# A change to a kernel

A Trainium2 kernel in Tile for eight cores. Each change is traced through the code before it is run; then its result is given, and at the end why.

## The inputs

From the reference program:

~~~python
kernel_name = 'mk_conv_preact_d1_conv_nchw64_f793cb'
~~~

The reference program's inputs, by name, type and shape, before any split over the cores:

~~~text
x: bfloat16 [8, 64, 224, 224]
L0_conv_W_id: bfloat16 [64, 64, 3, 3]
L0_conv_b_id: bfloat16 [64]
L0_conv_W_dl: bfloat16 [64, 64]
L0_conv_b_dl: bfloat16 [64]
L0_conv_W_al: bfloat16 [64, 64]
L0_conv_b_al: bfloat16 [64]
L0_conv_W1_low: bfloat16 [4, 64]
L0_conv_W2_low: bfloat16 [64, 4]
L0_conv_W_dh: bfloat16 [192, 192]
L0_conv_b_dh: bfloat16 [192]
L0_conv_W_ah: bfloat16 [192, 192]
L0_conv_b_ah: bfloat16 [192]
L0_conv_W1_high: bfloat16 [12, 192]
L0_conv_W2_high: bfloat16 [192, 12]
L0_conv_W_enc: bfloat16 [64, 256, 3, 3]
L0_conv_b_enc: bfloat16 [64]
~~~

## The kernel

This version passes the check below.

~~~python
import numpy as np
import ml_dtypes
import concourse.bass as bass
import concourse.tile as tile
from concourse import mybir
from concourse.libnrt import (
    PhysicalAddress,
    get_dma_mask_from_physical,
    logical_to_physical_core_id,
)
BF = mybir.dt.bfloat16
F32 = mybir.dt.float32
ALU = mybir.AluOpType
ACTF = mybir.ActivationFunctionType
AX = mybir.AxisListType
NC = 8
H = W = 224
C = 64
RS = H // NC
HALF = RS // 2
NK = HALF // 2
GN_N = 2 * H * W
EPS = 1e-5
DEC_LO = [-0.07576571478927333, -0.02963552764599851, 0.49761866763201545, 0.8037387518059161, 0.29785779560527736, -0.09921954357684722, -0.012603967262037833, 0.0322231006040427]
DEC_HI = [-0.0322231006040427, -0.012603967262037833, 0.09921954357684722, 0.29785779560527736, -0.8037387518059161, 0.49761866763201545, 0.02963552764599851, -0.07576571478927333]
MX = [0, 0, 6, 0, 0, 1, 1, 4, 5, 1, 3, 0, 0, 0, 3, 2]
MY = [0, 1, 0, 5, 2, 0, 2, 0, 0, 6, 0, 4, 6, 3, 5, 2]
def input_shard_spec():
    return {}
def _dilate(f, d):
    g = np.zeros((len(f) - 1) * d + 1)
    g[::d] = f
    return g
def _tables():
    base = np.convolve(_dilate(DEC_LO, 1), _dilate(DEC_LO, 2))
    gL = np.convolve(base, _dilate(DEC_LO, 4))
    gH = np.convolve(base, _dilate(DEC_HI, 4))
    n = H
    circ = {}
    for name, g in (("L", gL), ("H", gH)):
        m = np.zeros((n, n))
        for k, v in enumerate(g):
            m[np.arange(n), (np.arange(n) + k) % n] += v
        circ[name] = m
    def basis(u):
        b = np.cos(np.pi * u * (np.arange(n) + 0.5) / n) / np.sqrt(n)
        return b * np.sqrt(2.0) if u != 0 else b
    bs = np.stack([basis(u * 32) for u in range(7)], axis=1)
    proj = np.concatenate([circ["L"].T @ bs, circ["H"].T @ bs], axis=1)
    f = np.zeros((NC, 80, 2, 2, 74))
    for r in range(NC):
        for q in range(40):
            for par in range(2):
                rel = 2 * q + par if q < 39 else -2 + par
                for g in range(2):
                    dst = f[r, 40 * g + q, par, g]
                    for rho in range(30):
                        k = rel + 1 - rho
                        row = RS * r - 1 + rho
                        if 0 <= k < len(gL) and 0 <= row < H:
                            dst[2 * rho] = gL[k]
                            dst[2 * rho + 1] = gH[k]
                    if 0 <= rel < RS:
                        dst[60:74] = proj[RS * r + rel]
    ind = np.zeros((NC, 10, 4, W))
    for r in range(NC):
        for t, row in enumerate((RS * r, RS * r + 5, RS * r + 5, RS * r + RS - 1)):
            for dy in range(3):
                for dx in range(3):
                    for w in range(W):
                        ind[r, dy * 3 + dx, t, w] = 0 <= row + dy - 1 < H and 0 <= w + dx - 1 < W
            ind[r, 9, t, :] = 1
    hm = np.ones((NC, 128, 2))
    hm[0, :, 0] = 0
    hm[NC - 1, :, 1] = 0
    wf = np.zeros((112, 2, 462))
    for h in range(2):
        rows = slice(112 * h, 112 * h + 112)
        wf[:, h, 0:224] = circ["L"].T[rows]
        wf[:, h, 224:448] = circ["H"].T[rows]
        wf[:, h, 448:462] = proj[rows]
    psum = proj.sum(axis=0)
    d8 = (np.outer(psum, psum) / NC).reshape(2, 7, 2, 7).transpose(0, 2, 1, 3).reshape(196)
    dsum = np.array([bs[:, MX[g]].sum() * bs[:, MY[g]].sum() for g in range(16)])
    mask = np.zeros((49, 256))
    cf = np.zeros((128, 420))
    for o in range(256):
        g = o // 4 if o < 64 else (o - 64) // 12
        mask[MX[g] * 7 + MY[g], o] = 1
        if o < 64:
            cf[o, 384] = dsum[g]
        else:
            cf[(o - 64) % 96, 385 + (o - 64) // 96] = dsum[g]
    cf[:, 0:128] = np.kron(np.eye(64), np.ones((2, 2))) / GN_N
    for i in range(2):
        for c in range(64):
            for j in range(2):
                cf[i * 64 + c, 128 + 128 * i + j * 64 + c] = 1
    cf[:, 387] = 1.0
    gains = {"L": gL.sum(), "H": gH.sum()}
    for half, hh in enumerate("LH"):
        for kt, ww in enumerate("LH"):
            cf[64 * half : 64 * half + 64, 388 + kt] = -gains[hh] * gains[ww]
    for p in range(9):
        cf[p, 390 + p] = 1.0
    for p in range(128):
        cf[p, 400 + p % 2] = 1.0
        cf[p, 402 + p % 4] = 1.0
    cg = np.zeros((64, 452))
    cg[:, 0:196] = d8[None, :]
    cg[0:49, 196:452] = mask
    bf = ml_dtypes.bfloat16
    return dict(
        pf=f.reshape(NC, 80, 296).astype(bf),
        pi=ind.reshape(NC, 10, 896).astype(bf),
        hm=hm.astype(np.float32),
        wf=wf.reshape(112, 924).astype(bf),
        cf=cf.astype(np.float32),
        cg=cg.astype(np.float32),
        cb=np.eye(128).astype(bf),
    )
def kernel(tc, ins, outs):
    nc = tc.nc
    P = {k.replace("L0_conv_", ""): v for k, v in ins.items()}
    x = ins["x"]
    out = outs[0]
    T = _tables()
    dram = {k: nc.inline_tensor(v, name="tab_" + k) for k, v in T.items()}
    groups = [list(range(NC))]
    PE = nc.tensor
    V = nc.vector
    S = nc.scalar
    G = nc.gpsimd
    ET = mybir.EngineType
    from contextlib import ExitStack
    with ExitStack() as es:
        es.enter_context(tc.manual_schedule(engines={ET.PE, ET.Activation, ET.DVE, ET.SP, ET.Pool}))
        cp = es.enter_context(tc.sbuf_pool(name="cp", bufs=1))
        pA = es.enter_context(tc.psum_pool(name="pA", bufs=2))
        pB = es.enter_context(tc.psum_pool(name="pB", bufs=2))
        pC = es.enter_context(tc.psum_pool(name="pC", bufs=2))
        pid = nc.sync.partition_id()
        X = [cp.tile([128, 30, W], BF, name=f"X{p}") for p in range(4)]
        S1 = cp.tile([112, 2, 74, 64], BF, name="S1")
        bands = cp.tile([128, 30, 2, W], BF, name="bands")
        E = cp.tile([128, NK, 448], BF, name="E")
        cfT = cp.tile([128, 420], F32, name="cfT")
        cgT = cp.tile([64, 452], F32, name="cgT")
        cbT = cp.tile([128, 128], BF, name="cbT")
        pfT = cp.tile([128, 296], BF, name="pfT")
        indT = cp.tile([128, 4, W], BF, name="indT")
        hmT = cp.tile([128, 2], F32, name="hmT")
        wfT = cp.tile([112, 924], BF, name="wfT")
        junk = cp.tile([128, 10, W], BF, name="junk")
        x0s = ExitStack()
        x0p = x0s.enter_context(tc.sbuf_pool(name="x0p", bufs=1))
        x0 = x0p.tile([128, 32, 2, W], BF, name="x0")
        WidN = x0p.tile([64, 576], BF, name="WidN")
        WencN = x0p.tile([64, 2304], BF, name="WencN")
        WalN = cp.tile([64, 64], BF, name="WalN")
        WahN = x0p.tile([96, 2, 192], BF, name="WahN")
        WdlN = cp.tile([64, 64], BF, name="WdlN")
        WdhN = x0p.tile([96, 2, 192], BF, name="WdhN")
        W1lN = cp.tile([4, 64], BF, name="W1lN")
        W1hN = cp.tile([12, 192], BF, name="W1hN")
        W2lN = cp.tile([64, 4], BF, name="W2lN")
        W2hN = cp.tile([96, 2, 12], BF, name="W2hN")
        bvec = cp.tile([128, 8], BF, name="bvec")
        Bt = cp.tile([128, 64], BF, name="Bt")
        wz = cp.tile([128, 512], BF, name="wz")
        V.memset(wz[:], 0.0)
        splits = ((0, 9), (9, 15), (15, 24), (24, 32))
        G.dma_start(out=WidN[:], in_=P["W_id"][:, :, :, :].rearrange("o c a b -> o (c a b)"))
        G.dma_start(out=WencN[:], in_=P["W_enc"][:, :, :, :].rearrange("o c a b -> o (c a b)"))
        V.memset(pfT[64:128], 0.0)
        for i, (c0, c1) in enumerate(splits):
            (V if i < 2 else G).memset(x0[64:128, c0:c1].rearrange("p a b c -> p (a b c)").bitcast(F32), 0.0)
        V.memset(Bt[:], 0.0)
        V.memset(bvec[:], 0.0)
        V.memset(indT[:], 0.0)
        ident = cbT
        S.dma_start(out=cbT[:], in_=dram["cb"][:, :])
        pid_a = nc.scalar.partition_id()
        dummy = cp.tile([1, 1], F32, name="dummy")
        xv = x[:, :, :, :].rearrange("b c (r q two) w -> b r q c two w", r=NC, two=2)
        xr = x[:, :, :, :].rearrange("b c (r h) w -> b c r h w", r=NC)
        nb1 = (pid + 1) % NC
        nb7 = (pid + 7) % NC
        def load_rows(p, a, b):
            nc.sync.dma_start(
                out=X[p][:, 1 + a : 1 + b, :],
                in_=xr[2 * p : 2 * p + 2, :, bass.ds(pid, 1), a:b].rearrange("b c o h w -> (b c) (o h) w"),
            )
        def load_halo(p):
            nc.sync.dma_start(
                out=X[p][:, 0:1, :],
                in_=xr[2 * p : 2 * p + 2, :, bass.ds(nb7, 1), 27:28].rearrange("b c o h w -> (b c) (o h) w"),
            )
            nc.sync.dma_start(
                out=X[p][:, 29:30, :],
                in_=xr[2 * p : 2 * p + 2, :, bass.ds(nb1, 1), 0:1].rearrange("b c o h w -> (b c) (o h) w"),
            )
        def load_x0(blk, lo, n, q0, c0, c1, g, eng):
            eng.dma_start(
                out=x0[40 * g + lo : 40 * g + lo + n, c0:c1, :, :],
                in_=xv[0, bass.ds(blk, 1), q0 : q0 + n, 32 * g + c0 : 32 * g + c1].rearrange("o q c t w -> (o q) c t w"),
            )
        def load_x0s(c0, c1, g, eng=nc.sync, p=None):
            p = pid if p is None else p
            load_x0(p, 0, 14, 0, c0, c1, g, eng)
            load_x0((p + 1) % NC, 14, 14, 0, c0, c1, g, eng)
            load_x0((p + 2) % NC, 28, 11, 0, c0, c1, g, eng)
        load_x0s(0, 9, 0)
        load_x0s(0, 9, 1, S, pid_a)
        load_x0(nb7, 39, 1, 13, 0, 32, 0, nc.sync)
        load_x0((pid_a + 7) % NC, 39, 1, 13, 0, 32, 1, S)
        nc.sync.dma_start(out=pfT[0:80, :], in_=dram["pf"][bass.ds(pid, 1), :, :].rearrange("o p e -> (o p) e"))
        S.dma_start(out=WdlN[:], in_=P["W_dl"][:, :])
        S.dma_start(out=WdhN[:], in_=P["W_dh"][:, :].rearrange("(k p) c -> p k c", k=2))
        S.activation(dummy[:], wz[0:1, 0:1], ACTF.Sqrt)
        load_rows(0, 0, 14)
        for g in range(2):
            load_x0s(9, 15, g)
        load_rows(0, 14, 28)
        nc.sync.dma_start(out=cfT[:, 0:128], in_=dram["cf"][:, 0:128])
        for g in range(2):
            load_x0s(15, 24, g)
        for g in range(2):
            load_x0s(24, 32, g)
        nc.sync.dma_start(out=wfT[:], in_=dram["wf"][:, :])
        nc.sync.dma_start(out=cgT[:], in_=dram["cg"][:, :])
        nc.sync.dma_start(out=cfT[:, 128:420], in_=dram["cf"][:, 128:420])
        nc.sync.dma_start(out=hmT[:], in_=dram["hm"][bass.ds(pid, 1), :, :].rearrange("o p e -> (o p) e"))
        load_halo(0)
        nc.sync.dma_start(out=WalN[:], in_=P["W_al"][:, :])
        nc.sync.dma_start(out=WahN[:], in_=P["W_ah"][:, :].rearrange("(k p) c -> p k c", k=2))
        nc.sync.dma_start(out=indT[0:10], in_=dram["pi"][bass.ds(pid, 1), :, :].rearrange("o p (a b) -> (o p) a b", a=4))
        def load_pair(p):
            load_rows(p, 0, 14)
            load_rows(p, 14, 28)
            load_halo(p)
        G.dma_start(out=W1lN[:], in_=P["W1_low"][:, :])
        G.dma_start(out=W1hN[:], in_=P["W1_high"][:, :])
        G.dma_start(out=W2lN[:], in_=P["W2_low"][:, :])
        G.dma_start(out=W2hN[:], in_=P["W2_high"][:, :].rearrange("(k p) c -> p k c", k=2))
        col = lambda nm, a, b: P[nm][a:b].rearrange("(p one) -> p one", one=1)
        G.dma_start(out=bvec[0:64, 1:2], in_=col("b_dl", 0, 64))
        G.dma_start(out=bvec[0:96, 2:3], in_=col("b_dh", 0, 96))
        G.dma_start(out=bvec[0:96, 3:4], in_=col("b_dh", 96, 192))
        G.dma_start(out=bvec[0:64, 0:1], in_=col("b_id", 0, 64))
        G.dma_start(out=bvec[64:128, 0:1], in_=col("b_id", 0, 64))
        G.dma_start(out=bvec[0:64, 4:5], in_=col("b_al", 0, 64))
        G.dma_start(out=bvec[0:96, 5:6], in_=col("b_ah", 0, 96))
        G.dma_start(out=bvec[0:96, 6:7], in_=col("b_ah", 96, 192))
        G.dma_start(out=Bt[9:10, :], in_=P["b_enc"][:].rearrange("(one p) -> one p", one=1))
        Gm = cfT[:, 0:128]
        Rm = [cfT[:, 128:256], cfT[:, 256:384]]
        DCOL = cfT[0:96, 384:387]
        ONE = cfT[:, 387:388]
        NGAIN = cfT[:, 388:390]
        I9 = cfT[0:9, 390:399]
        SEL2 = cfT[:, 400:402]
        SEL4 = cfT[:, 402:406]
        D8 = cgT[:, 0:196]
        MASK = cgT[0:49, 196:452]
        def warm(n):
            for _ in range(n):
                ps = pC.tile([128, 512], F32, name="psWm", tag="c")
                PE.matmul(ps[:], wz[:, 0:128], wz[:], start=True, stop=True)
        W1T = cp.tile([96, 3, 12], BF, name="W1T")
        W2T = cp.tile([12, 3, 96], BF, name="W2T")
        WdT = cp.tile([64, 4, 192], BF, name="WdT")
        Wt = cp.tile([128, 9, 64], BF, name="Wt")
        WencT = x0p.tile([96, 3, 9, 64], BF, name="WencT")
        id2 = cp.tile([128, 64], BF, name="id2")
        bv = cp.tile([128, 8], F32, name="bv")
        bdD = cp.tile([96, 3], F32, name="bdD")
        V.memset(W1T[:], 0.0)
        V.memset(W2T[:], 0.0)
        V.memset(WencT[64:96, 0], 0.0)
        spl = ((0, 5), (5, 9))
        def bank(name, pool=pC, tag="c"):
            return pool.tile([128, 8, 64], F32, name=name, tag=tag)
        def id_transposes(s):
            t0, t1 = spl[s]
            ps = bank("psW")
            for t in range(t0, t1):
                for hh in range(2):
                    PE.matmul(ps[64 * hh : 64 * hh + 64, t - t0, :], WidN[:, t::9], ident[0:64, 0:64], start=True, stop=True)
            S.copy(Wt[:, t0:t1], ps[:, 0 : t1 - t0, :])
        def enc_transposes(blk, s, copy):
            k0, kn = ((0, 64), (64, 96), (160, 96))[blk]
            t0, t1 = spl[s]
            ps = bank("psE", pA, "a")
            for t in range(t0, t1):
                PE.matmul(ps[0:kn, t - t0, :], WencN[:, 9 * k0 + t : 9 * (k0 + kn) : 9], ident[0:64, 0:64], start=True, stop=True)
            return lambda: copy(WencT[0:kn, blk, t0:t1], ps[0:kn, 0 : t1 - t0, :])
        def wd_transposes():
            ps = pC.tile([128, 512], F32, name="psM", tag="c")
            PE.matmul(ps[0:64, 0:64], WdlN[:], ident[0:64, 0:64], start=True, stop=True)
            for k in range(2):
                PE.matmul(ps[0:64, 192 + 96 * k : 288 + 96 * k], WdhN[:, k, 0::3], ident[0:96, 0:96], start=True, stop=True)
            S.copy(WdT[:, 0, 0:64], ps[0:64, 0:64])
            S.copy(WdT[:, 1, :], ps[0:64, 192:384])
            ps = pC.tile([128, 512], F32, name="psM", tag="c")
            for b in range(1, 3):
                for k in range(2):
                    PE.matmul(ps[0:64, 192 * (b - 1) + 96 * k : 192 * (b - 1) + 96 * k + 96], WdhN[:, k, b::3], ident[0:96, 0:96], start=True, stop=True)
            S.copy(WdT[:, 2:4, :], ps[0:64, 0:384].rearrange("p (a b) -> p a b", a=2))
        def mlp_transposes():
            ps = pA.tile([128, 512], F32, name="psM", tag="a")
            PE.matmul(ps[0:64, 0:4], W1lN[:], ident[0:4, 0:4], start=True, stop=True)
            for k in range(2):
                PE.matmul(ps[0:96, 12 + 12 * k : 24 + 12 * k], W1hN[:, 96 * k : 96 * k + 96], ident[0:12, 0:12], start=True, stop=True)
            PE.matmul(ps[0:4, 64:128], W2lN[:], ident[0:64, 0:64], start=True, stop=True)
            for k in range(2):
                PE.matmul(ps[0:12, 128 + 96 * k : 224 + 96 * k], W2hN[:, k, :], ident[0:96, 0:96], start=True, stop=True)
            mlp_ps.append(ps)
        mlp_ps = []
        st = cp.tile([128, 4, 2], F32, name="st")
        sa = cp.tile([128, 4, 2], F32, name="sa")
        bn = cp.tile([128, 4, 14, 6], F32, name="bn")
        mv = cp.tile([128, 4, 3], F32, name="mv")
        def stat_v(p, q):
            V.bn_stats(bn[:, p, q], X[p][:, 1 + 2 * q : 3 + 2 * q, :].rearrange("p a b -> p (a b)"))
        def stat_a(p, na):
            src = X[p][:, 29 - na : 29, :]
            S.activation(junk[:, 0:na], src, ACTF.Square, accum_out=sa[:, p, 1:2])
            S.activation(junk[:, 0:na], src, ACTF.Identity, accum_out=sa[:, p, 0:1])
        def stat_end(p, na):
            nd = RS - na
            V.bn_aggr(mv[:, p, 0:2], bn[:, p, 0 : nd // 2])
            V.scalar_tensor_tensor(mv[:, p, 2:3], mv[:, p, 0:1], mv[:, p, 0:1], mv[:, p, 1:2], ALU.mult, ALU.add)
            if na:
                V.scalar_tensor_tensor(st[:, p, 0:1], mv[:, p, 0:1], float(nd * W), sa[:, p, 0:1], ALU.mult, ALU.add)
                V.scalar_tensor_tensor(st[:, p, 1:2], mv[:, p, 2:3], float(nd * W), sa[:, p, 1:2], ALU.mult, ALU.add)
            else:
                V.tensor_scalar(st[:, p, :], mv[:, p, 0:3:2], float(nd * W), None, ALU.mult)
        def allgather(dst, src):
            with tc.collective(replica_groups=groups, sems=1, shared_outs=[dst]) as cc:
                inc = cc.remote_dma_broadcast_einops(dst, src, remote_sem=cc.sems[0], repeat="R v e -> S (R v) e")
                cc.wait_inc(cc.sems[0], inc, acquire=[dst])
        def exchange(p0, n):
            nv = 2 * n
            ps = pC.tile([128, 512], F32, name="psX", tag="c")
            PE.matmul(ps[0:nv, 0:128], st[:, p0 : p0 + n, :].rearrange("p a b -> p (a b)"), Gm, start=True, stop=True)
            mine = cp.tile([nv, 128], F32, name=f"mine{p0}")
            V.tensor_copy(mine[:], ps[0:nv, 0:128])
            every = cp.tile([8 * nv, 128], F32, name=f"every{p0}")
            allgather(every[:], mine[:])
            return every
        mean = cp.tile([128, 5], F32, name="mean")
        rstd = cp.tile([128, 5], F32, name="rstd")
        sdv = cp.tile([128, 5], F32, name="sdv")
        shift = cp.tile([128, 5], F32, name="shift")
        cbias = cp.tile([128, 2, 4], F32, name="cbias")
        Wc = cp.tile([128, 4, 64], BF, name="Wc")
        edge = cp.tile([128, 4, 4], F32, name="edge")
        oneb = cp.tile([128, 1], BF, name="oneb")
        def affine(ps, cols, n, after=None):
            src = ps[:, 0 : 2 * n].rearrange("p (a b) -> p a b", b=2)
            sc = cp.tile([128, 2, n], F32, name=f"sc{cols.start}")
            dm = mean[:, cols]
            V.tensor_copy(dm, src[:, :, 0])
            V.tensor_tensor(sc[:, 0], dm, dm, ALU.mult)
            V.tensor_tensor(sc[:, 1], src[:, :, 1], sc[:, 0], ALU.subtract)
            V.tensor_scalar(sc[:, 1], sc[:, 1], 0.0, EPS, ALU.max, ALU.add)
            S.activation(sdv[:, cols], sc[:, 1], ACTF.Sqrt)
            if after:
                after()
            V.reciprocal(rstd[:, cols], sdv[:, cols])
            V.scalar_tensor_tensor(shift[:, cols], dm, -1.0, rstd[:, cols], ALU.mult, ALU.mult)
        def fold(p0, n):
            sl = slice(p0, p0 + n)
            ps2 = pC.tile([128, 512], F32, name="psR2", tag="c")
            for i in range(2):
                PE.matmul(ps2[:, 4 * i : 4 * i + n], Rm[i], mean[:, sl], start=True, stop=True)
            V.tensor_scalar(cbias[:, :, sl], ps2[:, 0:8].rearrange("p (a b) -> p a b", a=2)[:, :, 0:n], bv[:, 0:1], None, ALU.add)
        def fold_w(p0, n):
            for p in range(p0, p0 + n):
                V.scalar_tensor_tensor(Wc[:, p, :], id2[:], sdv[:, p : p + 1], Wt[:, 4, :], ALU.mult, ALU.add)
        def norm_halo(p, eng=V):
            for e in range(2):
                V.tensor_tensor(edge[:, p, 2 * e : 2 * e + 1], rstd[:, p : p + 1], hmT[:, e : e + 1], ALU.mult)
                V.tensor_tensor(edge[:, p, 2 * e + 1 : 2 * e + 2], shift[:, p : p + 1], hmT[:, e : e + 1], ALU.mult)
                row = 29 * e
                eng.tensor_scalar(X[p][:, row, :], X[p][:, row, :], edge[:, p, 2 * e : 2 * e + 1], edge[:, p, 2 * e + 1 : 2 * e + 2], ALU.mult, ALU.add)
        def norm(p, a, b, eng=V):
            eng.tensor_scalar(X[p][:, a:b, :], X[p][:, a:b, :], rstd[:, p : p + 1], shift[:, p : p + 1], ALU.mult, ALU.add)
        fv = pfT[:].rearrange("p (a b) -> p a b", a=2)
        S1e = [S1[:, h].rearrange("p k (g c) -> p c g k", g=2) for h in range(2)]
        ev = [0]
        def step1(c0, n, who=(V, S)):
            for h in range(2):
                ps = pB.tile([128, 512], F32, name="ps1", tag=f"b{ev[0] % 2}")
                for ci in range(n):
                    for par in range(2):
                        PE.matmul(
                            ps[0:112, 148 * ci : 148 * ci + 148],
                            x0[:, c0 + ci, par, 112 * h : 112 * h + 112],
                            fv[:, par, :],
                            start=par == 0,
                            stop=par == 1,
                        )
                eng = S.copy if who[h] is S else V.tensor_copy
                eng(S1e[h][:, c0 : c0 + n], ps[0:112, 0 : 148 * n].rearrange("p (c g k) -> p c g k", g=2, k=74))
                ev[0] += 1
        bsh = cp.tile([128, 2, 3], F32, name="bsh")
        scl = cp.tile([128, 3], F32, name="scl")
        def step2(rho, who=(S, S), tag="c"):
            ps = (pC if tag == "c" else pB).tile([128, 512], F32, name="ps2", tag=tag)
            for h in range(2):
                PE.matmul(ps[:, 0:448], S1[:, h, 2 * rho : 2 * rho + 2, :].rearrange("p a b -> p (a b)"), wfT[:, 462 * h : 462 * h + 448], start=h == 0, stop=h == 1)
            e = 1 if rho == 0 else 2 if rho == 29 else 0
            for kt in range(2):
                src = ps[:, 224 * kt : 224 * kt + 224]
                if who[kt] is not S:
                    who[kt].tensor_scalar(bands[:, rho, kt, :], src, scl[:, e : e + 1], bsh[:, kt, e : e + 1], ALU.mult, ALU.add)
                else:
                    S.activation(bands[:, rho, kt, :], src, ACTF.Identity, bias=bsh[:, kt, e : e + 1], scale=scl[:, e : e + 1])
        rng = {0: (slice(1, 224), slice(0, 223)), 1: (slice(0, 224), slice(0, 224)), 2: (slice(0, 223), slice(1, 224))}
        taps = [4, 1, 7, 0, 3, 6, 2, 5, 8]
        Weff = cp.tile([128, 2, 9, 64], BF, name="Weff")
        lk = cp.tile([128, 448], F32, name="lk")
        etaps = [1, 0, 2, 4, 3, 5, 7, 6, 8]
        def enc(k, mid=None):
            ps = pA.tile([128, 2, W], F32, name="psEn", tag="a")
            for n, (kt, t) in enumerate([(kt, t) for kt in range(2) for t in etaps]):
                if n == 9 and mid:
                    mid()
                dy, dx = divmod(t, 3)
                oc, ic = rng[dx]
                for j in range(2):
                    r0 = 14 * j + 2 * k + dy
                    PE.matmul(ps[64 * j : 64 * j + 64, :, oc], Weff[:, kt, t, :], bands[:, r0 : r0 + 2, kt, ic], start=n == 0, stop=False)
            for j in range(2):
                t0 = 0 if (j == 0 and k == 0) else 2 if (j == 1 and k == NK - 1) else 1
                PE.matmul(ps[64 * j : 64 * j + 64], Bt[:], indT[:, t0 : t0 + 2, :], start=False, stop=True)
            pf = ps[:].rearrange("p a b -> p (a b)")
            S.activation(lk[:], pf, ACTF.Copy, scale=0.01)
            V.tensor_tensor(E[:, k, :], pf, lk[:], ALU.max)
        def conv(k, p, pt=None, n0=0, n1=9):
            if pt is None:
                pt = [pB.tile([128, 512], F32, name=f"pt{i}", tag=f"b{i}") for i in range(2)]
            for n, t in list(enumerate(taps))[n0:n1]:
                dy, dx = divmod(t, 3)
                oc, ic = rng[dx]
                for j in range(2):
                    for i in range(2):
                        r0 = 14 * j + 2 * k + dy
                        hs = slice(64 * i, 64 * i + 64)
                        w = Wc[hs, p, :] if t == 4 else Wt[hs, t, :]
                        PE.matmul(
                            pt[i][64 * j : 64 * j + 64, 0:448].rearrange("p (a b) -> p a b", a=2)[:, :, oc],
                            w,
                            X[p][hs, r0 : r0 + 2, ic],
                            start=n == 0,
                            stop=n == 8,
                        )
            return pt
        def evict(k, p, pt, stage, s0, step):
            for i in range(2):
                V.scalar_tensor_tensor(stage[:, s0 + step * i, :], pt[i][:, 0:448], cbias[:, i, p : p + 1], E[:, k, :], ALU.add, ALU.add)
        NA = 4
        NP = (RS - NA) // 2
        warm(10)
        id_transposes(0)
        id_transposes(1)
        warm(3)
        step1(0, 3)
        step1(3, 3)
        step1(6, 3)
        mlp_transposes()
        V.tensor_copy(W1T[0:64, 0, 0:4], mlp_ps[0][0:64, 0:4])
        V.tensor_copy(W1T[:, 1:3, :], mlp_ps[0][0:96, 12:36].rearrange("p (a b) -> p a b", a=2))
        V.tensor_copy(W2T[0:4, 0, 0:64], mlp_ps[0][0:4, 64:128])
        V.tensor_copy(W2T[:, 1:3, :], mlp_ps[0][0:12, 128:320].rearrange("p (a b) -> p a b", a=2))
        wd_transposes()
        for blk in range(2):
            for h in range(2):
                enc_transposes(blk, h, S.copy)()
                warm(1)
        for q in range(7):
            stat_v(0, q)
        step1(9, 3, (S, S))
        step1(12, 3, (S, S))
        stat_a(0, NA)
        for q in range(7, NP):
            stat_v(0, q)
        stat_end(0, NA)
        enc_transposes(2, 0, S.copy)()
        enc_transposes(2, 1, S.copy)()
        warm(5)
        step1(15, 3, (S, S))
        ev0 = exchange(0, 1)
        V.memset(X[1][0:1, 1, 0:2], 0.0)
        load_pair(1)
        step1(18, 3, (S, V))
        step1(21, 3, (S, V))
        V.tensor_copy(bv[:], bvec[:])
        V.tensor_copy(oneb[:], ONE)
        V.tensor_tensor(bdD[:], bv[0:96, 1:4], DCOL, ALU.mult)
        V.tensor_copy(id2[0:64, :], ident[0:64, 0:64])
        V.tensor_copy(id2[64:128, :], ident[64:128, 64:128])
        step1(24, 3, (S, V))
        psd = pC.tile([128, 512], F32, name="psd", tag="c")
        PE.matmul(psd[:, 0:2], ev0[:], SEL2[0:16, :], start=True, stop=True)
        PE.matmul(psd[0:64, 2:4], ev0[:, 0:64], SEL2[0:16, :], start=True, stop=True)
        PE.matmul(psd[64:128, 2:4], ev0[:, 0:64], SEL2[0:16, :], start=True, stop=True)
        src = psd[:, 0:4].rearrange("p (a b) -> p a b", b=2)
        sc = cp.tile([128, 2, 2], F32, name="sc0")
        c5 = slice(0, 5, 4)
        V.tensor_copy(mean[:, c5], src[:, :, 0])
        V.tensor_tensor(sc[:, 0], mean[:, c5], mean[:, c5], ALU.mult)
        V.tensor_tensor(sc[:, 1], src[:, :, 1], sc[:, 0], ALU.subtract)
        V.tensor_scalar(sc[:, 1], sc[:, 1], 0.0, EPS, ALU.max, ALU.add)
        S.activation(sdv[:, c5], sc[:, 1], ACTF.Sqrt)
        step1(27, 3, (S, S))
        step1(30, 2, (S, S))
        m0, a0 = mean[:, 4:5], rstd[:, 4:5]
        V.reciprocal(rstd[:, c5], sdv[:, c5])
        WdS = cp.tile([64, 4, 192], BF, name="WdS")
        nm0 = cp.tile([64, 1], F32, name="nm0")
        V.tensor_scalar(nm0[:], mean[0:64, 4:5], -1.0, None, ALU.mult)
        V.tensor_copy(scl[:, 0:1], a0)
        V.scalar_tensor_tensor(shift[:, 0:1], mean[:, 0:1], -1.0, rstd[:, 0:1], ALU.mult, ALU.mult)
        V.tensor_scalar(WdS[:, 0, 0:64], WdT[:, 0, 0:64], rstd[0:64, 4:5], None, ALU.mult)
        V.tensor_scalar(WdS[:, 1:4, :], WdT[:, 1:4, :], rstd[0:64, 4:5], None, ALU.mult)
        for e in range(2):
            V.tensor_tensor(scl[:, 1 + e : 2 + e], a0, hmT[:, e : e + 1], ALU.mult)
        for kt in range(2):
            V.tensor_scalar(bsh[:, kt, :], scl[:], m0, NGAIN[:, kt : kt + 1], ALU.mult, ALU.mult)
        S.activation(dummy[:], wz[0:1, 0:1], ACTF.Sigmoid)
        norm_halo(0, G)
        norm(0, 1, 4, G)
        norm(0, 14, 18, G)
        psz = pC.tile([128, 512], F32, name="psz", tag="c")
        psz4 = psz[0:64, 0:196].rearrange("p (h a u v) -> p h a u v", h=2, a=2, u=7)
        for hu in range(2):
            for u in range(7):
                for h in range(2):
                    PE.matmul(
                        psz4[:, hu, :, u, :],
                        S1[:, h, 60 + 7 * hu + u, :],
                        wfT[:, 462 * h + 448 : 462 * h + 462],
                        start=h == 0,
                        stop=h == 1,
                    )
        zg = cp.tile([64, 4, 49], BF, name="zg")
        V.scalar_tensor_tensor(zg[:].rearrange("p a b -> p (a b)"), D8, nm0[:], psz[0:64, 0:196], ALU.mult, ALU.add)
        fold_w(0, 1)
        step2(0)
        psp = pA.tile([128, 512], F32, name="psp", tag="a")
        PE.matmul(psp[0:49, 0:64], zg[:, 0, :], WdS[:, 0, 0:64], start=True, stop=True)
        for b in range(3):
            PE.matmul(psp[0:49, 64:256], zg[:, 1 + b, :], WdS[:, 1 + b, :], start=b == 0, stop=b == 2)
        pm = x0p.tile([49, 256], BF, name="pm")
        V.tensor_tensor(pm[:], psp[0:49, 0:256], MASK, ALU.mult)
        step2(1)
        psy = pA.tile([128, 512], F32, name="psy", tag="a")
        PE.matmul(psy[0:1, 0:256], oneb[0:49, :], pm[:], start=True, stop=True)
        ymine = x0p.tile([1, 256], BF, name="ymine")
        V.tensor_copy(ymine[:], psy[0:1, 0:256])
        yall = cp.tile([8, 256], BF, name="yall")
        allgather(yall[:], ymine[:])
        step2(2, (V, V))
        fold(0, 1)
        pt00 = conv(0, 0, None, 0, 1)
        stat_v(1, 0)
        psq = pA.tile([128, 512], F32, name="psq", tag="a")
        for k, o0 in enumerate((0, 64, 160)):
            PE.matmul(psq[0:96, k : k + 1], yall[:, o0 : o0 + 96], oneb[0:8, :], start=True, stop=True)
        yv = cp.tile([96, 3], BF, name="yv")
        V.tensor_tensor(yv[:], psq[0:96, 0:3], bdD[:], ALU.add)
        V.memset(X[2][0:1, 1, 0:2], 0.0)
        load_pair(2)
        load_pair(3)
        conv(0, 0, pt00, 1, 2)
        psh = pA.tile([128, 512], F32, name="psh", tag="a")
        PE.matmul(psh[0:12, 0:1], W1T[:, 0, :], yv[:, 0:1], start=True, stop=True)
        for k in range(2):
            PE.matmul(psh[0:12, 1:2], W1T[:, 1 + k, :], yv[:, 1 + k : 2 + k], start=k == 0, stop=k == 1)
        hid = cp.tile([12, 2], BF, name="hid")
        V.tensor_scalar(hid[:], psh[0:12, 0:2], 0.0, None, ALU.max)
        conv(0, 0, pt00, 2, 3)
        pss = pA.tile([128, 512], F32, name="pss", tag="a")
        PE.matmul(pss[0:96, 0:1], W2T[:, 0, :], hid[:, 0:1], start=True, stop=True)
        for k in range(2):
            PE.matmul(pss[0:96, 1 + k : 2 + k], W2T[:, 1 + k, :], hid[:, 1:2], start=True, stop=True)
        sg = cp.tile([96, 3], F32, name="sg")
        S.activation(sg[:], pss[0:96, 0:3], ACTF.Sigmoid)
        sWl = x0p.tile([64, 64], BF, name="sWl")
        S.activation(sWl[:], WalN[:], ACTF.Copy, scale=sg[0:64, 0:1])
        step2(3)
        sWh = x0p.tile([96, 2, 192], BF, name="sWh")
        sba = x0p.tile([96, 3, 9], BF, name="sba")
        for k in range(2):
            V.tensor_scalar(sWh[:, k], WahN[:, k], sg[:, 1 + k : 2 + k], None, ALU.mult)
        step2(14, (S, S))
        for kt in range(2):
            for s, (t0, t1) in enumerate(spl):
                ps = bank("psF", (pA, pB)[kt], f"b{s}" if kt else "a")
                if kt == 0:
                    PE.matmul(ps[0:64, 0 : t1 - t0, :], sWl[:], WencT[0:64, 0, t0:t1, :], start=True, stop=True)
                    hb = ((64, 1),)
                else:
                    hb = ((0, 0), (64, 2))
                for p0, b in hb:
                    for k in range(2):
                        PE.matmul(ps[p0 : p0 + 64, 0 : t1 - t0, :], sWh[:, k, b::3], WencT[:, 1 + k, t0:t1, :], start=k == 0, stop=k == 1)
                (S.copy if s == 1 else V.tensor_copy)(Weff[:, kt, t0:t1], ps[:, 0 : t1 - t0, :])
        step2(15, (S, S))
        step2(16, (V, V))
        for blk in range(3):
            S.activation(sba[:, blk], bv[0:96, 4 + blk : 5 + blk].to_broadcast([96, 9]), ACTF.Copy, scale=sg[:, blk : blk + 1])
        step2(17, (S, S))
        for a, b in ((4, 7), (18, 22), (7, 10), (22, 25), (10, 14), (25, 29)):
            norm(0, a, b, G)
        conv(0, 0, pt00, 3, 9)
        b9 = x0p.tile([9, 9, 64], F32, name="b9")
        def bias_row():
            for s, (t0, t1) in enumerate(spl):
                ps9 = pC.tile([128, 8, 64], F32, name="ps9", tag="c")
                for blk in range(3):
                    PE.matmul(ps9[0:9, 0 : t1 - t0, :], sba[:, blk, :], WencT[:, blk, t0:t1, :], start=blk == 0, stop=blk == 2)
                V.tensor_tensor(b9[:, t0:t1], ps9[0:9, 0 : t1 - t0, :], I9[:, t0:t1].rearrange("p (a one) -> p a one", one=1).to_broadcast([9, t1 - t0, 64]), ALU.mult)
            with nc.allow_low_precision("bias row"):
                V.tensor_reduce(Bt[0:9, :], b9[:].rearrange("p t o -> p o t"), AX.X, ALU.add)
        pools = {}
        ov = out[:, :, :, :].rearrange("b o (r j k) w -> r j o b (k w)", r=NC, j=2)
        nship = [0]
        def ship(b0, nb, k0, nk, stage):
            land = pools["lnd"].tile([128, 7, 4, 448], BF, name="land")
            if nb * nk == 2:
                parts = [[1, 2, 3, 4, 5], [6, 7]]
            else:
                parts = [[1], [2, 4], [3, 5], [6, 7]]
            part_of = {r: g for g, rs in enumerate(parts) for r in rs}
            with tc.collective(
                replica_groups=groups,
                sems=len(parts),
                shared_outs=[land[:]],
                alternate_barrier_sems=True,
                stream=f"ship{nship[0] % 2}",
            ) as cc:
                nship[0] += 1
                for arm in tc.SwitchCoreId([ET.Pool, ET.SP], n=128):
                    lg = arm.logical
                    r = lg % NC
                    if r == 0:
                        cc.wait_entry_barrier(synchronizes=[land[:]])
                        for j in range(2):
                            hs = slice(64 * j, 64 * j + 64)
                            nc.sync.dma_start(
                                out=ov[0, j, :, b0 : b0 + nb, 448 * k0 : 448 * (k0 + nk)],
                                in_=stage[hs, 0 : nb * nk].rearrange("p (b s) e -> p b (s e)", b=nb),
                            )
                        for g, rs in enumerate(parts):
                            inc = sum(
                                get_dma_mask_from_physical(
                                    logical_to_physical_core_id(q, 0), logical_to_physical_core_id(0, 0)
                                ).bit_count()
                                for q in rs
                            )
                            cc.wait_inc(cc.sems[g], inc, acquire=[land[:, q - 1] for q in rs])
                            if nb * nk == 2:
                                for j in range(2):
                                    for b in range(nb):
                                        nc.sync.dma_start(
                                            out=ov[rs[0] : rs[-1] + 1, j, :, b0 + b, 448 * k0 : 448 * (k0 + nk)].rearrange("r o e -> o r e"),
                                            in_=land[64 * j : 64 * j + 64, rs[0] - 1 : rs[-1], b],
                                        )
                            else:
                                for rr in rs:
                                    for j in range(2):
                                        nc.sync.dma_start(
                                            out=ov[rr, j, :, b0 : b0 + nb, 448 * k0 : 448 * (k0 + nk)],
                                            in_=land[64 * j : 64 * j + 64, rr - 1].rearrange("p (b s) e -> p b (s e)", b=nb),
                                        )
                    else:
                        tgt = PhysicalAddress.from_phys(logical_to_physical_core_id(lg - r, arm.node_id_4), node_id=arm.node_id_4)
                        mask = get_dma_mask_from_physical(arm.pa.phys, tgt.phys)
                        cc.remote_dma(
                            land[:, r - 1, 0 : nb * nk].rearrange("p a e -> p (a e)"),
                            stage[:, 0 : nb * nk].rearrange("p a e -> p (a e)"),
                            remote_sem=cc.sems[part_of[r]],
                            pid=tgt.pnc,
                            routing_id=tgt.rid,
                            dma_engine_mask=mask,
                        )
        def new_stage():
            return pools["stg"].tile([128, 4, 448], BF, name="stage")
        fills = []
        def fill(n):
            for _ in range(min(n, len(fills))):
                fills.pop(0)()
        def rows_of(k):
            return [r for r in (2 * k + 2, 2 * k + 3, 2 * k + 16, 2 * k + 17) if r < 14 or r > 17] if 0 < k < NK else []
        NB = 10
        def add_stats(p):
            for q in range((RS - NB) // 2):
                fills.append(lambda q=q: stat_v(p, q))
            fills.append(lambda: stat_end(p, NB))
        def add_norm(p):
            fills.append(lambda: norm_halo(p))
            for a in range(1, 29, 7):
                fills.append(lambda a=a: norm(p, a, a + 7))
        evs = {}
        def take(p0, n):
            psr = pC.tile([128, 512], F32, name="psr", tag="c")
            sel = SEL2[0:16, :] if n == 1 else SEL4[0:32, :]
            PE.matmul(psr[:, 0 : 2 * n], evs[p0][:], sel, start=True, stop=True)
            affine(psr, slice(p0, p0 + n), n)
            fold_w(p0, n)
        def put(p0, n):
            evs[p0] = exchange(p0, n)
        def unit(k, p, stage, s0, step, n1=4, n2=4, pt=None):
            pt = pt or conv(k, p)
            fill(n1)
            evict(k, p, pt, stage, s0, step)
            fill(n2)
        dummy_sqrt = lambda: S.activation(dummy[:], wz[0:1, 0:1], ACTF.Sqrt)
        def mid0():
            bias_row()
            stat_a(1, NB)
            for q in range(1, (RS - NB) // 2):
                stat_v(1, q)
            stat_end(1, NB)
        def woven(k, p, rows, who=(S, S)):
            pt = conv(k, p, None, 0, 2)
            for i, rho in enumerate(rows):
                step2(rho, who)
                conv(k, p, pt, 2 + 2 * i, min(9, 4 + 2 * i))
            conv(k, p, pt, 2 + 2 * len(rows), 9)
            return pt
        enc(0, mid0)
        x0s.close()
        pools["stg"] = es.enter_context(tc.sbuf_pool(name="stg", bufs=3))
        pools["lnd"] = es.enter_context(tc.sbuf_pool(name="lnd", bufs=2))
        stageA = new_stage()
        put(1, 1)
        dummy_sqrt()
        evict(0, 0, pt00, stageA, 0, 1)
        ship(0, 2, 0, 1, stageA)
        fill(99)
        add_stats(2)
        pt = woven(1, 0, (4, 5, 18, 19))
        fill(3)
        take(1, 1)
        norm_halo(1)
        for a in (1, 15):
            norm(1, a, a + 14)
        enc(1)
        stat_a(2, NB)
        fold(1, 1)
        stageB = new_stage()
        evict(1, 0, pt, stageB, 0, 1)
        ship(0, 2, 1, 1, stageB)
        stageC = new_stage()
        unit(0, 1, stageC, 0, 2, 0, 2)
        unit(1, 1, stageC, 1, 2, 0, 99)
        ship(2, 2, 0, 2, stageC)
        add_stats(3)
        def inner(k, n, mid=None, late=None):
            rows = rows_of(k)
            pt = woven(k, 0, rows)
            if mid:
                mid()
            fill(n)
            enc(k)
            if late:
                late()
            stage = new_stage()
            evict(k, 0, pt, stage, 0, 1)
            unit(k, 1, stage, 2, 1, n // 2, n)
            ship(0, 4, k, 1, stage)
        def outer(p, k):
            stage = new_stage()
            unit(k, p, stage, 0, 2, 2, 2)
            unit(k + 1, p, stage, 1, 2, 2, 2)
            ship(2 * p, 2, k, 2, stage)
        inner(2, 4, lambda: put(2, 1), lambda: stat_a(3, NB))
        def mid3():
            fill(99)
            take(2, 1)
            add_norm(2)
            fill(99)
            put(3, 1)
        inner(3, 0, mid3, lambda: fold(2, 1))
        outer(2, 0)
        outer(2, 2)
        take(3, 1)
        add_norm(3)
        inner(4, 0, lambda: fill(99), lambda: fold(3, 1))
        outer(3, 0)
        outer(3, 2)
        inner(5, 0)
        outer(2, 4)
        inner(6, 0)
        outer(3, 4)
        stage = new_stage()
        unit(6, 2, stage, 0, 1)
        unit(6, 3, stage, 2, 1)
        ship(4, 4, 6, 1, stage)
~~~

## The check

Each version is built for the chip and then run in the instruction-level simulator with its race detector on. The run must end, and the outputs must be finite and agree with the reference within bounds. A version can fail by a data race, a semaphore race, a deadlock, NaN or inf, wrong values, a read of memory that it has not written, or a refusal by the build. The simulator fills memory that was never written with NaN and refuses most reads of bytes that still belong to an earlier tile. Tile gives a tile its slot at its first write; tiles of one tag take their slots in the order in which the code first writes them, while other ready work may be reordered; a deadlock over slots is found when the kernel is built.

## Change 1, to the kernel above

~~~diff
--- before.py
+++ after.py
@@ -147,14 +147,14 @@
         cfT = cp.tile([128, 420], F32, name="cfT")
         cgT = cp.tile([64, 452], F32, name="cgT")
         cbT = cp.tile([128, 128], BF, name="cbT")
-        pfT = cp.tile([128, 296], BF, name="pfT")
+        pfT = cp.tile([80, 296], BF, name="pfT")
         indT = cp.tile([128, 4, W], BF, name="indT")
         hmT = cp.tile([128, 2], F32, name="hmT")
         wfT = cp.tile([112, 924], BF, name="wfT")
         junk = cp.tile([128, 10, W], BF, name="junk")
         x0s = ExitStack()
         x0p = x0s.enter_context(tc.sbuf_pool(name="x0p", bufs=1))
-        x0 = x0p.tile([128, 32, 2, W], BF, name="x0")
+        x0 = x0p.tile([80, 32, 2, W], BF, name="x0")
         WidN = x0p.tile([64, 576], BF, name="WidN")
         WencN = x0p.tile([64, 2304], BF, name="WencN")
         WalN = cp.tile([64, 64], BF, name="WalN")
@@ -169,12 +169,10 @@
         Bt = cp.tile([128, 64], BF, name="Bt")
         wz = cp.tile([128, 512], BF, name="wz")
         V.memset(wz[:], 0.0)
-        splits = ((0, 9), (9, 15), (15, 24), (24, 32))
         G.dma_start(out=WidN[:], in_=P["W_id"][:, :, :, :].rearrange("o c a b -> o (c a b)"))
         G.dma_start(out=WencN[:], in_=P["W_enc"][:, :, :, :].rearrange("o c a b -> o (c a b)"))
-        V.memset(pfT[64:128], 0.0)
-        for i, (c0, c1) in enumerate(splits):
-            (V if i < 2 else G).memset(x0[64:128, c0:c1].rearrange("p a b c -> p (a b c)").bitcast(F32), 0.0)
+        G.dma_start(out=WdlN[:], in_=P["W_dl"][:, :])
+        G.dma_start(out=WdhN[:], in_=P["W_dh"][:, :].rearrange("(k p) c -> p k c", k=2))
         V.memset(Bt[:], 0.0)
         V.memset(bvec[:], 0.0)
         V.memset(indT[:], 0.0)
@@ -215,8 +213,6 @@
         load_x0(nb7, 39, 1, 13, 0, 32, 0, nc.sync)
         load_x0((pid_a + 7) % NC, 39, 1, 13, 0, 32, 1, S)
         nc.sync.dma_start(out=pfT[0:80, :], in_=dram["pf"][bass.ds(pid, 1), :, :].rearrange("o p e -> (o p) e"))
-        S.dma_start(out=WdlN[:], in_=P["W_dl"][:, :])
-        S.dma_start(out=WdhN[:], in_=P["W_dh"][:, :].rearrange("(k p) c -> p k c", k=2))
         S.activation(dummy[:], wz[0:1, 0:1], ACTF.Sqrt)
         load_rows(0, 0, 14)
         for g in range(2):
@@ -463,46 +459,50 @@
                 V.scalar_tensor_tensor(stage[:, s0 + step * i, :], pt[i][:, 0:448], cbias[:, i, p : p + 1], E[:, k, :], ALU.add, ALU.add)
         NA = 4
         NP = (RS - NA) // 2
-        warm(10)
-        id_transposes(0)
-        id_transposes(1)
-        warm(3)
+        warm(12)
         step1(0, 3)
+        warm(1)
         step1(3, 3)
+        warm(1)
         step1(6, 3)
+        warm(1)
         mlp_transposes()
         V.tensor_copy(W1T[0:64, 0, 0:4], mlp_ps[0][0:64, 0:4])
         V.tensor_copy(W1T[:, 1:3, :], mlp_ps[0][0:96, 12:36].rearrange("p (a b) -> p a b", a=2))
         V.tensor_copy(W2T[0:4, 0, 0:64], mlp_ps[0][0:4, 64:128])
         V.tensor_copy(W2T[:, 1:3, :], mlp_ps[0][0:12, 128:320].rearrange("p (a b) -> p a b", a=2))
-        wd_transposes()
-        for blk in range(2):
-            for h in range(2):
-                enc_transposes(blk, h, S.copy)()
-                warm(1)
+        id_transposes(0)
+        id_transposes(1)
+        enc_transposes(0, 0, S.copy)()
+        enc_transposes(0, 1, S.copy)()
+        warm(3)
         for q in range(7):
             stat_v(0, q)
         step1(9, 3, (S, S))
+        warm(1)
         step1(12, 3, (S, S))
-        stat_a(0, NA)
         for q in range(7, NP):
             stat_v(0, q)
+        wd_transposes()
+        enc_transposes(1, 0, S.copy)()
+        stat_a(0, NA)
         stat_end(0, NA)
-        enc_transposes(2, 0, S.copy)()
-        enc_transposes(2, 1, S.copy)()
-        warm(5)
+        warm(8)
         step1(15, 3, (S, S))
         ev0 = exchange(0, 1)
         V.memset(X[1][0:1, 1, 0:2], 0.0)
         load_pair(1)
         step1(18, 3, (S, V))
+        enc_transposes(1, 1, V.tensor_copy)()
         step1(21, 3, (S, V))
         V.tensor_copy(bv[:], bvec[:])
         V.tensor_copy(oneb[:], ONE)
         V.tensor_tensor(bdD[:], bv[0:96, 1:4], DCOL, ALU.mult)
         V.tensor_copy(id2[0:64, :], ident[0:64, 0:64])
         V.tensor_copy(id2[64:128, :], ident[64:128, 64:128])
+        warm(1)
         step1(24, 3, (S, V))
+        enc_transposes(2, 0, S.copy)()
         psd = pC.tile([128, 512], F32, name="psd", tag="c")
         PE.matmul(psd[:, 0:2], ev0[:], SEL2[0:16, :], start=True, stop=True)
         PE.matmul(psd[0:64, 2:4], ev0[:, 0:64], SEL2[0:16, :], start=True, stop=True)
@@ -517,6 +517,7 @@
         S.activation(sdv[:, c5], sc[:, 1], ACTF.Sqrt)
         step1(27, 3, (S, S))
         step1(30, 2, (S, S))
+        enc_transposes(2, 1, S.copy)()
         m0, a0 = mean[:, 4:5], rstd[:, 4:5]
         V.reciprocal(rstd[:, c5], sdv[:, c5])
         WdS = cp.tile([64, 4, 192], BF, name="WdS")
~~~

### Trace

1. Hunks in order.
 - `pfT` goes from 128 to 80 partitions, with the same 592 bytes per partition.
 - `x0` goes from 128 to 80 partitions, with the same 32·2·224·2 = 28672 bytes per partition.
 - `splits`, the memset of `pfT[64:128]` and the four memsets of `x0[64:128, ...]` go. Two `G.dma_start` lines for `WdlN` and `WdhN` arrive after `WencN`.
 - The two `S.dma_start` lines for `WdlN` and `WdhN` go.
 - The opening PE schedule is reordered: `warm` counts change (tag "c"), `id_transposes` (tag "c") follow the MLP part, and `wd_transposes` (tag "c") move behind the second `stat_v` loop. `enc_transposes` (tag "a") are spread out, one with `V.tensor_copy`, and `stat_a` moves down.
 - `enc_transposes(2, 1, S.copy)` lands after `step1(30, 2, ...)`.

2. Does the contraction still have both operands, fully written? `step1` uses `x0[:, c0 + ci, par, 112 * h : 112 * h + 112]`, [80, 112], against `fv[:, par, :]`, [80, 148]. `fv` comes from `pfT[:]`, so K is 80 on both sides, starting at partition 0. A K that is no multiple of 32 already occurs, for example `oneb[0:49, :]` with `pm[:]`. Partitions 80 to 127 used to contribute zero times zero, so the sum is unchanged.

3. Which rows of `x0` are written? For g = 0, `load_x0s` writes partitions 0–13, 14–27 and 28–38, and the `nb7` load writes partition 39. For g = 1 the same gives 40–53, 54–67, 68–78 and 79. In channels, the three-part loads run 0:9, 9:15, 15:24, 24:32, and the single-row loads run 0:32. The 80 × 32 rectangle is complete. `pfT[0:80, :]` is loaded whole. Without the memsets no written region is lost, because all memset rows under 80 were overwritten by these DMAs.

4. What ordering went with the memsets? They placed a write before the DMAs into partitions 64–79. Nothing read the zeros below 80, and rows above no longer exist. `splits` has no other reader: the later loops use `spl`, defined separately, and the load calls carry literal numbers.

5. Space and reuse. A tile takes its bytes on all partitions, so neither tile's footprint grows. After `x0s.close()` the pools "stg" and "lnd" may take bytes of `x0`. The last reader of `x0` is `step1(30, 2)`, a PE matmul tracked by the tile's accessors. `stage` is written by `evict` on all 128 partitions before it ships. Partitions 80–127 in that range have no older pending access.

6. `WdlN` and `WdhN` on the Pool queue. The previous ACT-queue load is a hardware-generated one, and by the Trainium skill's DMA page casts are for GpSimd only, so source and tile dtypes already agree. A plain copy from GpSimd is legal. The pattern "(k p) c -> p k c" with 96 partitions is the shape already used on that queue for `W2hN`. The first readers are in `wd_transposes`, now later than before, and the tile dependency makes PE wait for the DMA. Pool has nothing in front but two DMA issues.

7. Tag "c", two slots. Order: 12 `psWm`, then single `psWm` around the first steps, two `psW`, three `psWm`, one more `psWm`, two `psM`, eight `psWm`, `psX`, one `psWm`, `psd`. A `psWm` has no reader and is freed when its matmul is done. `psW` is freed by `S.copy(Wt[:, t0:t1], ...)`, and `psM` by the `S.copy` into `WdT`. At most two tiles at a time wait for a reader that precedes the next code on ACT. Can ACT be stuck there? Its earlier work is the h = 1 copies of steps 0, 3 and 6, each fed by PE work already in front. No cycle.

8. Tag "a", two slots: `psM` (mlp), `psE` for (0,0), (0,1), (1,0), (1,1), (2,0), (2,1), then `psp`, `psy`. The mlp tile is released by the four V copies issued directly after it. On V these stand behind the h = 0 copies of steps 0, 3, 6. The third tile, (0,1), waits for those copies, which depend only on G loads and PE work already issued. Each later `psE` is copied by ACT or V at the call. The tags "b0" and "b1" still alternate by `ev[0] % 2`, and the step1 sequence 0, 3, ..., 30 is unchanged.

9. Does the statistic exchange form a loop? PE: `wd_transposes`, enc(1,0), `warm(8)`, step1(15), then the `psX` matmul. ACT: WdT copies, enc copy, `stat_a`, step1(15) copies. V: `stat_v` 0–11, `stat_end(0, 4)`, which needs `sa`. The step1(15) banks need earlier step copies, all ACT work in front of it. `st` is complete when `stat_end` ends and PE then proceeds. Finite chain.

10. Is anything read before its moved producer? `Wt` is first read in `fold_w(0, 1)`. `WdT` is first read in the `WdS` multiplies, after enc(2,1). `WencT` is first read in the Weff matmuls, long after. `W1T` and `W2T` are unmoved. Blocks (0,0) through (2,1) are each called once: (0,0), (0,1), (1,0), (1,1), (2,0), (2,1), so all six pieces exist. Rows 64–95 of block 0 keep the V memset.

11. The new V copy: `WencT[0:96, 1, 5:9]` from `ps[0:96, 0:4, :]`, fp32 PSUM to bf16 SBUF. VectorE may read PSUM, and all 96 × 4 × 64 elements were written by the four matmuls. On V it sits between the step1(18) and step1(21) h = 1 copies; PE issues its matmuls between the same two. The matching positions leave no cycle. `enc_transposes(2, 0)` on ACT comes after the step1(24) h = 0 copy and before the Sqrt that needs `psd`; PE likewise issues it before `psd`.

12. PSUM bank safety. Every moved group owns its own tile, and a slot passes on only after the reader's release, so PE and a reader do not meet in one bank. The semaphores of the collectives and their order in the program are untouched.

13. Weighing. No fault was found. The riskiest new access is the 80-partition contraction in `step1`; it is closed by the `load_x0` row count and by `pfT[0:80, :]`. Next is the reordered ACT/PE/V sequence around `stat_a`, whose waits all point to earlier work. The forecast is that the version passes.

Verdict before the run: it passes the check (chance of passing: 93 in 100).

### Result

The version passed the check.

## Why change 1 passed

A near version read memory that it had not written, or went out of bounds:

~~~text
concourse.bass_interp.WorkerFailure: Worker process crashed during simulation: 1 (exit code 1), 2 (exit code 1), 3 (exit code 1), 4 (exit code 1), 5 (exit code 1), 6 (exit code 1), 7 (exit code 1), 8 (exit code 1)
Worker 1 raised RuntimeError: Attempt to read data for sbuf tensor sa_219 (id: 45) accessed memory that's uninitialized
(The other workers' errors are in this exception's `raised`, and on stderr.)
~~~

From that version to this one:

~~~diff
--- before.py
+++ after.py
@@ -484,8 +484,8 @@
         for q in range(7, NP):
             stat_v(0, q)
-        stat_end(0, NA)
         wd_transposes()
         enc_transposes(1, 0, S.copy)()
         stat_a(0, NA)
+        stat_end(0, NA)
         warm(8)
         step1(15, 3, (S, S))
~~~

The place most easily broken is the moved statistics pair. `stat_a(p, na)` writes `sa` through `accum_out=sa[:, p, 1:2]` and `accum_out=sa[:, p, 0:1]`. `stat_end(0, NA)` reads both columns in the two `scalar_tensor_tensor` lines under `if na:`, which run because NA = 4 is nonzero.

The change moves `stat_a(0, NA)` below the second `stat_v` loop, behind the likewise moved `wd_transposes()` and `enc_transposes(1, 0, S.copy)()`, and puts `stat_end(0, NA)` on the line after it. Tile derives dependencies from the access history in the order the code issues the instructions, so the read finds the earlier ACT write and waits for it.

The near version left `stat_end(0, NA)` above `wd_transposes()`, ahead of `stat_a`. No write of `sa` then preceded the read, so Tile had nothing to make it wait for. The message names tensor `sa_219` as uninitialized; the reading instruction is not named, but is likely the first `scalar_tensor_tensor` on `sa[:, p, 0:1]`.

The narrowing also holds: `x0` and `pfT` both end at partition 80, and the loads fill rows 0–39 and 40–79, so the removed memsets leave no unwritten row.

On a chip. No chip run of this version is shown, and a pass in the simulator leaves that open.

The trace in hindsight. The forecast was right. Step 9 came closest to the deciding point: it lists `stat_a` on ACT and says `stat_end(0, 4)` "needs `sa`", but uses this only to rule out a cycle. It never says that the write must precede the read in the code, and step 10, the check of moved producers, leaves `sa` out; step 13 covers it only with waits that "all point to earlier work". Recounted: 12 `stat_v` calls, 28672 bytes per partition of `x0`, 80 loaded rows, six `psE` pieces; these numbers hold. Two deadlock arguments are too narrow, without harm to their conclusion. Step 8 says that the copies "depend only on G loads and PE work already issued", but the MLP matmuls also read `ident`, which `S.dma_start(out=cbT[:], ...)` loads, and the h = 0 copies in front of them need the `x0` and `pfT` loads of the SP and ACT queues. Step 7 names only the h = 1 copies of steps 0, 3 and 6 as earlier ACT work; that fits `psW`, but in front of the `psM` copies of `wd_transposes` ACT also has the `Wt` copies, two `psE` copies and the copies of steps 9 and 12, all fed by PE work issued before. The pass settles the doubt about the 80-row contraction in the simulator only; a deadlock over the slots of tags "a" and "c" is found when the kernel is built, and none was.

To carry over. When a statement group is moved in a manually ordered Tile kernel, list each tile that the moved lines write or read and check that its writer is still issued before its first reader, accumulator outputs such as `accum_out` included.
